# A change to a kernel

A Trainium2 kernel in raw Bass. Each change is traced through the code before it is run; then its result is given, and at the end why.

## The inputs

From the reference program:

~~~python
kernel_name = 'mk_prb_d4_jaxref_r8_e15e8f'
~~~

The reference program's inputs, by name, type and shape:

~~~text
L0_attn_x: float32 [4, 1024, 128]
L0_attn_ln_w: float32 [128]
L0_attn_ln_b: float32 [128]
L0_attn_f_inW: float32 [512, 128]
L0_attn_f_convW: float32 [256, 1, 4]
L0_attn_f_convb: float32 [256]
L0_attn_f_xprojW: float32 [40, 256]
L0_attn_f_dtW: float32 [256, 8]
L0_attn_f_dtb: float32 [256]
L0_attn_f_A_log: float32 [256, 16]
L0_attn_f_Dskip: float32 [256]
L0_attn_f_outW: float32 [128, 256]
L0_attn_b_inW: float32 [512, 128]
L0_attn_b_convW: float32 [256, 1, 4]
L0_attn_b_convb: float32 [256]
L0_attn_b_xprojW: float32 [40, 256]
L0_attn_b_dtW: float32 [256, 8]
L0_attn_b_dtb: float32 [256]
L0_attn_b_A_log: float32 [256, 16]
L0_attn_b_Dskip: float32 [256]
L0_attn_b_outW: float32 [128, 256]
L0_attn_proj_W: float32 [128, 256]
L0_attn_proj_b: float32 [128]
L0_ffn_gate_w: float32 [8, 128]
L0_ffn_gate_b: float32 [8]
L0_ffn_expert_w: float32 [8, 128, 128]
L0_ffn_expert_b: float32 [8, 128]
L1_attn_w_q: float32 [128]
L1_attn_w_k: float32 [128]
L1_attn_w_v: float32 [128]
L1_attn_w_o: float32 [128]
L1_ffn_w1: float32 [8, 512, 128]
L1_ffn_b1: float32 [8, 512]
L1_ffn_w2: float32 [8, 128, 512]
L1_ffn_b2: float32 [8, 128]
L2_attn_W_in: float32 [812, 128]
L2_attn_W_out: float32 [128, 256]
L2_attn_dt_bias: float32 [4]
L2_attn_B_bias: float32 [4, 128]
L2_attn_C_bias: float32 [4, 128]
L2_attn_B_norm_w: float32 [128]
L2_attn_C_norm_w: float32 [128]
L2_attn_D_param: float32 [4]
L2_ffn_weight: float32 [128, 128]
L2_ffn_alpha: float32 [1]
L2_ffn_bias: float32 [128]
L3_attn_W_qkv: float32 [128, 384]
L3_attn_b_qkv: float32 [384]
L3_attn_W_out: float32 [128, 128]
L3_attn_b_out: float32 [128]
L3_ffn_router_w: float32 [8, 128]
L3_ffn_w1: float32 [8, 512, 128]
L3_ffn_b1: float32 [8, 512]
L3_ffn_w2: float32 [8, 128, 512]
L3_ffn_b2: float32 [8, 128]
~~~

## The kernel

This version passes the check below. Parts that the changes do not touch are left out, as marked.

~~~python
import itertools
from contextlib import ExitStack
import numpy as np
import concourse.bass as bass
from concourse import mybir
from concourse.alu_op_type import AluOpType as ALU
ACT = mybir.ActivationFunctionType
F32 = mybir.dt.float32
BF16 = mybir.dt.bfloat16
AX_X = mybir.AxisListType.X
ds = bass.ds
P = 128
B, S, D = 4, 1024, 128
TOK = B * S
NT = TOK // P
CH = 512
# ... lines 17 to 21 left out
        self.sem = k.sem(name)
# ... lines 23 to 32 left out
        self.sem, self.base = k.step_sems[engine], k.step_base[engine]
        self.pos, self.order, self.emitted = {}, [], []
# ... lines 35 to 64 left out
class Kit:
# ... lines 66 to 68 left out
        self.nc, self.ctx, self.ins, self.out = nc, ctx, ins, out
# ... lines 70 to 72 left out
    def sem(self, name):
        return self.ctx.enter_context(self.nc.semaphore(name))
    def sb(self, name, shape, dt=F32, ctx=None):
        return (ctx or self.ctx).enter_context(self.nc.sbuf_tensor(name, shape, dt))
# ... lines 77 to 83 left out
        self.sem, self.next = k.sem(name), 0
# ... lines 85 to 93 left out
def load_stage(k):
    nc, ins = k.nc, k.ins
    k.x_tm = k.sb("x_tm", [P, NT, D])
    k.xnT = k.sb("xnT", [P, TOK])
    k.ident = k.sb("ident", [P, P])
# ... lines 99 to 101 left out
    k.ps = k.ctx.enter_context(nc.psum_tensor("ps", [P, 8, CH], F32))
    k.s_load, k.s_x = k.sem("s_load"), [k.sem(f"s_x{g}") for g in range(NT // 4)]
    steps = Steps(k, "pool", ["ones", "one", "eps", "halfpi", "zero"])
    with nc.Block() as block:
        @block.sync
        def _(sp):
            x = ins["x"].rearrange("b (j p) d -> p (b j) d", p=P)
            for g, loaded in enumerate(k.s_x):
                sp.dma_start(k.x_tm[:, g * 4:g * 4 + 4, :], x[:, g * 4:g * 4 + 4, :]).then_inc(loaded, 16)
                if g == 0:
                    sp.dma_start(k.ident[:], ins["ident"]).then_inc(k.s_load, 16)
# ... lines 113 to 131 left out
def norm_stage(k, tag, src, keep=None, loads=None):
    nc = k.nc
    with ExitStack() as ctx:
        stats = k.sb(f"{tag}_stats", [P, NT, 6], ctx=ctx)
        tmp = k.sb(f"{tag}_tmp", [P, 6, NT], ctx=ctx)
        xn = k.sb(f"{tag}_xn", [P, 2, 4, D], ctx=ctx)
# ... lines 138 to 212 left out
ITEMS = [(d, b) for d in range(2) for b in range(B)]
# ... lines 214 to 216 left out
class Marks:
    def __init__(self, k, name, names):
        self.sem, self.names, self.count = k.sem(name), names, 0
# ... lines 220 to 225 left out
def mamba_weights(k, ctx, E):
    ins = k.ins
    sb = lambda x, shape, dt=F32: k.sb("m_" + x, shape, dt, ctx=ctx)
    W = {"inz": sb("inw_z", [P, 2, DI]), "wk": E["wk"],
# ... lines 230 to 243 left out
    loads = []
# ... lines 245 to 263 left out
def front_stage(k, pad, W, loads, E, gating, rest):
    nc, ins = k.nc, k.ins
    with ExitStack() as ctx:
        sb = lambda x, shape, dt=F32: k.sb("f0_" + x, shape, dt, ctx=ctx)
# ... lines 268 to 271 left out
        rows = sb("rows", [P, 4, 4, D])
        parts, first = NT // 4, 2
        half = NT // 2
        order = [(g, kind) for g in range(parts) for kind in "ab"]
        chain = lambda h: [f"{x}{h}" for x in ("msum", "diff", "m2", "diff2", "var", "mean", "rstd", "part", "var2", "again",
                                               "both")]
        early, late = [f"w{g}{x}" for g, x in order[:2 * first]], [f"w{g}{x}" for g, x in order[2 * first:]]
# ... lines 279 to 286 left out
        with nc.Block() as block:
            @block.sync
            def _(sp):
# ... lines 290 to 301 left out
                sp.wait_ge(W["loaded"], 16 * len(loads))
            @block.vector
            def _(dve):
# ... lines 305 to 332 left out
                def normalize(n):
                    g, kind = order[n]
# ... lines 335 to 375 left out
            def _(act):
# ... lines 377 to 382 left out
                def evacuate(n):
                    g, kind = order[n]
# ... lines 385 to 422 left out
def mamba_stage(k, pad, W, E):
    nc, ins = k.nc, k.ins
    with ExitStack() as ctx:
        sb = lambda x, shape, dt=F32: k.sb("m_" + x, shape, dt, ctx=ctx)
# ... lines 427 to 438 left out
        ps = k.ps
# ... lines 440 to 476 left out
        with nc.Block() as block:
            @block.sync
            def _(sp):
# ... lines 480 to 483 left out
                for n in range(NST):
# ... lines 485 to 489 left out
                    sp.dma_start(rowB[:, n % 4, :], bc[i, s, chunk(i, x)].partition_broadcast(P)).then_inc(s_B[n % 4], 16)
# ... lines 491 to 495 left out
                    sp.dma_start(rowC[:, n % 4, :], bc[i, NS + s, chunk(i, x)].partition_broadcast(P)).then_inc(s_C[n % 4], 16)
# ... lines 497 to 506 left out
            def _(pe):
# ... lines 508 to 515 left out
                def take(bank, sem, count):
                    if reader[bank]:
                        pe.wait_ge(*reader[bank])
                    reader[bank] = (sem, count)
# ... lines 520 to 563 left out
                def project(i, x):
# ... lines 565 to 567 left out
                    first = chunk(i, x).start
# ... lines 569 to 610 left out
            def _(act):
# ... lines 612 to 623 left out
                def rows(i):
# ... lines 625 to 667 left out
                def weights(n):
# ... lines 669 to 674 left out
                def keep(n):
# ... lines 676 to 755 left out
            def _(dve):
# ... lines 757 to 778 left out
                def residual(i, x):
# ... lines 780 to 782 left out
                    first = (ITEMS[i][1] * S + chunk(i, x).start) // P
                    r = k.x_tm[:, first:first + 4, :].rearrange("p t d -> p (t d)")
                    V_LATE.done(dve.tensor_tensor(r, r, ps[:, bankP + 1 - x, :], ALU.add), f"x{x}", i)
                def scan(n):
# ... lines 787 to 796 left out
                    for c in range(HALF):
                        m = n * HALF + c
                        dve.wait_ge(decayed, m + 1)
                        first = carry[:, s, c:c + 1] if x else 0.0
                        dve.tensor_tensor_scan(time(h[:, n % NBUF, c, :]), time(ps[:, bankA + m % 3, :]),
                                               time(dBx[:, n % NBUF, c, :]), first, ALU.mult, ALU.add).then_inc(scanned, 1)
# ... lines 803 to 849 left out
def moe0_weights(k, ctx):
    ins = k.ins
    sb = lambda x, shape, dt=F32: k.sb("e0_" + x, shape, dt, ctx=ctx)
    E = {"wk": sb("conv_w", [P, 2, CONV, DI]), "eb": sb("expert_b", [P, NE]), "projb": sb("proj_b", [P, 1]),
# ... lines 854 to 859 left out
def moe0_stage(k, E, loads):
    nc = k.nc
    with ExitStack() as ctx:
        sb = lambda x, shape, dt=F32: k.sb("e0_" + x, shape, dt, ctx=ctx)
# ... lines 864 to 867 left out
        rows = sb("rows", [P, 4, 4, D])
# ... lines 869 to 871 left out
        back = lambda i: [f"x{i}", f"bn{i}"]
# ... lines 873 to 885 left out
        with nc.Block() as block:
# ... lines 887 to 890 left out
            def _(pe):
                def expert(i, e):
# ... lines 893 to 897 left out
                def back(i):
# ... lines 899 to 1016 left out
HEADS, HD = 16, D // 16
DFF = 4 * D
FT = DFF // P
HALVES = S // CH
PAIRS = [(n, m) for n in range(B) for m in range(n, B)]
NPAIR = HALVES * len(PAIRS)
PER_HALF = NE // HALVES
def expert_pieces():
    first, last = [], []
# ... lines 1026 to 1035 left out
    count = len(PAIRS)
# ... lines 1037 to 1043 left out
def layer1_weights(k, ctx):
    ins = k.ins
    sb = lambda x, shape, dt=F32: k.sb("l1_" + x, shape, dt, ctx=ctx)
    W = {"w": sb("w", [P, 4]), "head": sb("head", [P, P]), "w1": sb("w1", [P, NE, DFF]),
         "w2": sb("w2", [P, NE, FT, D]), "b1": sb("b1", [P, NE, FT]), "b2": sb("b2", [P, NE, D])}
    W["small"], W["expert"] = k.sem("l1_small"), [k.sem(f"l1_expert{e}") for e in range(NE)]
    def loads(sp):
# ... lines 1051 to 1054 left out
        for e, loaded in enumerate(W["expert"]):
            sp.dma_start(W["w1"][:, e, :], ins["L1f_w1T"][:, e, :]).then_inc(loaded, 16)
            sp.dma_start(W["w2"][:, e], ins["L1f_w2T"][:, e]).then_inc(loaded, 16)
            if e == 1:
                sp.dma_start(W["b2"][:], ins["L1f_b2"].partition_broadcast(P)).then_inc(W["small"], 16)
        sp.wait_ge(W["small"], 64)
    return W, loads
def layer1_stage(k, W, loads):
    nc = k.nc
    with ExitStack() as ctx:
        sb = lambda x, shape, dt=F32: k.sb("l1_" + x, shape, dt, ctx=ctx)
        sg, qk, head = sb("signs", [P, 4]), sb("qk", [P, 1]), W["head"]
        NPROD, NATT, NHID, NY = 6, 4, 4, 4
# ... lines 1068 to 1073 left out
        rows = sb("rows", [P, 4, B, D])
        early, late = range(PER_HALF), range(PER_HALF, NE)
# ... lines 1076 to 1078 left out
        order = [(q // len(PAIRS), *PAIRS[q % len(PAIRS)]) for q in range(NPAIR)]
# ... lines 1080 to 1103 left out
        with nc.Block() as block:
# ... lines 1105 to 1204 left out
            def _(pe):
# ... lines 1206 to 1213 left out
                def hidden(e, f):
                    if f == 0:
                        pe.wait_ge(W["expert"][e], 32)
# ... lines 1217 to 1316 left out
def mamba3_gates_stage(k, L):
    nc = k.nc
    with ExitStack() as ctx:
        sb = lambda x, shape, dt=F32: k.sb("g2_" + x, shape, dt, ctx=ctx)
# ... lines 1321 to 1327 left out
        wt, nw, keep = L["ternary"], L["norm_w"], L["keep"]
# ... lines 1329 to 1331 left out
        of = lambda *xs: [f"{x}{u}" for u in range(groups) for x in xs]
# ... lines 1333 to 1351 left out
        eight = lambda x: x.rearrange("p (g n) -> p g n", n=P)
        th_bank = lambda c: (4, 5, 0, 1, 2, 3, 4, 5)[c]
        with nc.Block() as block:
# ... lines 1355 to 1361 stand in the diff
                    if u >= 3:
                        when(pe, V, f"bcn{u - 3}")
                    if u == 2:
# ... lines 1365 to 1495 left out
                step(dve.tensor_tensor(t1[:], t1[:], t3[:], ALU.add), "sp")
# ... lines 1497 to 1563 left out
def mamba3_chunks_stage(k, L):
    nc = k.nc
    with ExitStack() as ctx:
        sb = lambda x, shape, dt=F32: k.sb("c2_" + x, shape, dt, ctx=ctx)
        xs, xns = sb("x", [P, 2, DI2]), sb("xn", [P, 2, P])
# ... lines 1569 to 1782 left out
def layer2_weights(k, ctx):
    ins, s_w = k.ins, k.sem("s_g2_weights")
    sb = lambda x, shape, dt=F32: k.sb("l2_" + x, shape, dt, ctx=ctx)
# ... lines 1786 to 1789 left out
         "keep": sb("keep", [P, NT, H2]), "alpha": sb("alpha", [P, 1])}
    def weights(sp):
        loads = [(L["winT"][:], ins["L2a_winT"]), (L["ternary"][:], ins["L2f_weightT"]),
# ... lines 1793 to 1804 left out
        sp.wait_ge(s_w, 16 * len(loads))
    return L, weights
def layer2(k, L):
    with ExitStack() as ctx:
        sb = lambda x, shape, dt=F32: k.sb("l2_" + x, shape, dt, ctx=ctx)
        L.update({x: sb(x, [P, NT, H2]) for x in ("adt", "cum", "wdiag", "v", "wb", "cend")})
        L.update(weff=sb("weff", [P, D]), winD=sb("winD", [P, H2, HP]), zs=sb("zs", [P, 2, TOK]), bc=sb("bc", [P, NT, 2 * P]),
# ... lines 1812 to 1814 left out
GH = 4
NG = HEADS // GH
NI = B * NG
QT = S // P
COMBO_Q = (0, 1, 2, 0, 1, 0)
COMBO_K = (0, 0, 0, 1, 1, 2)
NCMB = len(COMBO_Q)
RUNS = ((0, 3), (3, 2), (5, 1))
KROWS = NCMB * HD
TILES = [(qc, kt) for qc in range(S // CH) for kt in range((qc + 1) * CH // P)]
NSLOT = 256
NTILE = (2 * TOK + NE * (NSLOT - 1)) // NSLOT
ROWS = NTILE * NSLOT
SLOTS = NI + 2
HROW = (0, 64)
WIDTH = [(qc + 1) * CH - max(qc * CH, kt * P) for qc, kt in TILES]
FIRST_Q = [max(qc * CH, kt * P) for qc, kt in TILES]
DIAG = [g for g, (qc, kt) in enumerate(TILES) if kt * P >= qc * CH]
# ... lines 1833 to 1845 stand in the diff
    for t in range(QT):
        for x in range(0, (t + 1) * P, CH):
            w = min(CH, (t + 1) * P - x)
# ... lines 1849 to 1857 left out
def tiles_of(s):
    return PER_SLOT.get(s, range(0))
# ... lines 1860 to 1864 left out
def ring_tables():
    s_at, t_at = {}, {}
# ... lines 1867 to 1878 left out
    for s in range(SLOTS + 1):
        b = s - 2
        back = 0 <= b < NI
        if 0 <= s - 1 < NI:
            add(s_at, ("Z", s - 1))
        for g in range(GROUPS):
# ... lines 1885 to 1898 left out
            for i in units[1:]:
                add(s_at, ("S", s, i))
            if s == 0 and g == 0:
                add(s_at, ("C",))
            for bb, part in projected(s, g):
                project(bb, part)
            if g == 2 and b >= 1:
                add(s_at, ("X", b - 1, 1))
            if g == 6 and back:
                add(s_at, ("X", b, 0))
            if merged_batch(s) is not None and g in (4, 5):
                add(s_at, ("A", merged_batch(s), g - 4))
            if merged_batch(s) is not None and g in (8, 9):
                add(s_at, ("Y", merged_batch(s), g - 8))
    return s_at, t_at
def attn3_stage(k, R):
    nc, ins = k.nc, k.ins
    with ExitStack() as ctx:
        sb = lambda x, shape, dt=F32: k.sb("a3_" + x, shape, dt, ctx=ctx)
        qs = [sb(f"q{u}", [P, 2, S], BF16) for u in range(4)]
        ks = [sb(f"k{u}", [P, 2, S], BF16) for u in range(4)]
        constsb = sb("consts_bf16", [P, 2, 2, P], BF16)
        mx = sb("mx", [P, 2, 2, 2, QT, 2])
        m = sb("m", [P, 2, 2 * 2 * QT])
        mT, mr = sb("mT", [32, 2, P]), sb("mr", [32, 2, P])
        mp = sb("m_parts", [32, 3, P], BF16)
        pT = sb("pT", [P, 3, GH, CH])
        oT = sb("oT", [P, 2, CH])
# ... lines 1927 to 1941 stand in the diff
        work, hot, tot, incl, pos, seg, pr, cmp, m3, den, slot, tiles, ends, te = (
            spare[:, e - n:e] for e, n in zip(itertools.accumulate(sizes), sizes))
        m3 = m3.rearrange("p (r t) -> p r t", r=3)
        work, hot = (x.rearrange("p (r t e) -> p r t e", r=2, e=NE) for x in (work, hot))
# ... lines 1946 to 1960 stand in the diff
        sums_done, sums_copied = k.sem("a3_sums_done"), k.sem("a3_sums_copied")
        masked, max_done, parts = k.sem("a3_masked"), k.sem("a3_max_done"), k.sem("a3_parts")
        split, inverse, combined = k.sem("a3_split"), k.sem("a3_inverse"), k.sem("a3_combined")
# ... lines 1964 to 1972 left out
        VS = Steps(k, "dve", ["tot", "incl", "t1", "t2", "t3", "ends", "base", "excl", "off", "pos", "mine", "slot", "int",
                              "cmp", "te", "clip", "teint"])
        wide8 = lambda x: x.unsqueeze(2).to_broadcast([P, NT, NE])
        def whole(b):
            return early if b < 2 else late
# ... lines 1978 to 1983 left out
        with nc.Block() as block:
            @block.sync
            def _(sp):
# ... lines 1987 to 1992 left out
                sp.dma_start(seg, ins["segments"].partition_broadcast(P)).then_inc(s_seg, 16)
# ... lines 1994 to 2000 left out
                def stacks(c):
# ... lines 2002 to 2009 left out
                    for r in range(2):
                        for row, w in RUNS:
                            rows = slice(HROW[r] + row * HD, HROW[r] + (row + w) * HD)
                            q = R["qk"][0, c, 0:w, :, 2 * r:2 * r + 2, :].rearrange("c d h s -> (c d) (h s)") if w == 1 else \
                                R["qk"][0, c, 0:w, :, 2 * r:2 * r + 2, :].rearrange("c d h s -> (c d) h s")
                            dst = qs[u][rows].rearrange("p h s -> p (h s)") if w == 1 else qs[u][rows]
                            sp.dma_start(dst, q).then_inc(s_qk[u], 16)
                            kk = R["qk"][1, c, COMBO_K[row], :, 2 * r:2 * r + 2, :].rearrange("d h s -> d (h s)")
                            sp.dma_start(ks[u][rows].rearrange("p h s -> p (h s)"),
                                         kk.unsqueeze(0).to_broadcast([w, HD, 2 * S])).then_inc(s_qk[u], 16)
# ... lines 2020 to 2027 left out
                def load_tile(kt):
                    u = kt % 4
                    if kt >= 4:
                        sp.wait_ge(s_done, s_at["DOWN", kt - 4] + 1)
                    else:
                        sp.wait_ge(R["scattered"], 16 * 2 * NT)
                    e = sp.value_load(R["expert"][0:1, kt:kt + 1], min_val=0, max_val=NE - 1)
                    sp.dma_start(xs[:, u], R["rows"][kt * NSLOT:(kt + 1) * NSLOT, :].rearrange("(a p) d -> p a d", p=P))\
                      .then_inc(s_t[u], 16)
                    sp.dma_start(w1[:, u, :], ins["L3f_w1T"][:, ds(e, 1), :].rearrange("p a n -> p (a n)")).then_inc(s_t[u], 16)
# ... lines 2038 to 2047 stand in the diff
                for s in range(SLOTS):
                    if 0 <= s - 1 < NI:
                        maxima(s - 1)
                    if s == FIRST_SLOT - 1:
                        for kt in range(4):
                            load_tile(kt)
# ... lines 2054 to 2064 stand in the diff
                        sp.wait_ge(s_read, s_at["Y", n, u] + 1)
                        if u == 0:
                            sp.wait_ge(combined, n * 16 + 16)
                        sp.dma_start(out[:, n, 4 * u:4 * u + 4, :], k.x_tm[:, n * 8 + 4 * u:n * 8 + 4 * u + 4, :])\
                          .then_inc(s_out, 16)
                sp.wait_ge(s_out, 16 * 2 * B)
                sp.wait_ge(s_c, 64)
                sp.wait_ge(s_o, 48)
                for u in range(4):
                    sp.wait_ge(s_qk[u], 16 * 4 * len(RUNS) * NI // 4)
# ... lines 2075 to 2081 stand in the diff
                    for t in range(2) if part < 2 else ():
                        n = t_at["P", b, part, t]
                        if n >= 3:
                            pe.wait_ge(t_read, n - 2)
                        pe.matmul(k.ps[:, tbank(n), :], w[:, part, :], k.xnT[:, b * S + t * CH:b * S + t * CH + CH],
                                  start=True, stop=True).then_inc(t_done, 1)
                    if part == 2:
                        bank = take_s("V", b)
                        for t in range(QT):
                            mm = pe.matmul(k.ps[:, bank + t // 4, t % 4 * P:t % 4 * P + P],
                                           k.xnT[:, b * S + t * P:b * S + t * P + P], w[:, 2, :], start=True, stop=True)
# ... lines 2093 to 2099 left out
                def count():
                    bank = take_s("C")
                    when(pe, VR, "hots")
                    all_hot = hot.rearrange("p r t e -> p (r t e)")
                    pe.matmul(k.ps[:, bank, :], k.triu[:], all_hot, start=True, stop=True)
                    pe.matmul(k.ps[:, bank + 1, :], k.ones[:], all_hot, start=True, stop=True).then_inc(s_done, 1)
                def take_s(*key):
                    n = s_at[key]
                    if n >= 2:
                        pe.wait_ge(s_read, n - 1)
                    return sbank(n)
                def score(c, i):
# ... lines 2112 to 2117 left out
                    for j, e in enumerate(es):
                        for r in range(2):
                            rows = slice(HROW[r], HROW[r] + KROWS)
                            mm = pe.matmul(k.ps[:, bank + r, j * w:j * w + w], qs[u][rows, e, t * P:t * P + P],
                                           ks[u][rows, e, x:x + w], start=True, stop=not diag, skip_group_check=True)
                        for half in range(2 if diag else 0):
                            for r in range(2):
                                rows = slice(HROW[r], HROW[r] + 64)
# ... lines 2126 to 2129 left out
                def turn_max(c):
                    bank = take_s("Z", c)
                    pe.wait_ge(max_done, c + 1)
                    pe.transpose(k.ps[0:32, bank, 0:P], m[:, c % 2, :], k.ident[:]).then_inc(s_done, 1)
                def scoreT(c, g, i):
# ... lines 2135 to 2141 left out
                    for j, e in enumerate(es):
                        for r in range(2):
                            rows = slice(HROW[r], HROW[r] + KROWS + 3)
                            mm = pe.matmul(k.ps[:, tbank(n + r), j * w:j * w + w], ks[u][rows, e, kt * P:kt * P + P],
                                           qs[u][rows, e, q0:q0 + w], start=True, stop=True, skip_group_check=True)
                            if j == len(es) - 1:
                                mm.then_inc(t_done, 1)
                def sums(c, g):
# ... lines 2150 to 2152 left out
                    if c % NG == 0 and g == 0:
                        pe.wait_ge(s_read, s_at["V", c // NG] + 1)
                        pe.wait_ge(turned_one, 1)
                    if g in DIAG:
                        pe.wait_ge(masked, c * len(DIAG) + DIAG.index(g) + 1)
                    else:
                        pe.wait_ge(t_read, after_t(c, g))
                    for hd in range(GH):
                        mm = pe.matmul(k.ps[32 * hd:32 * hd + HD + 1, bankO, CH - w:CH], R["v"][:, c, kt, hd, :],
# ... lines 2162 to 2164 left out
                def turn_sums(c, half):
                    bank = take_s("X", c, half)
                    pe.wait_ge(sums_copied, 2 * c + half + 1)
                    for t in range(4):
                        mm = pe.transpose(k.ps[:, bank, t * P:t * P + P], oT[:, half, t * P:t * P + P], k.ident[:])
                    mm.then_inc(s_done, 1)
                def turn_rows(kt):
# ... lines 2172 to 2178 stand in the diff
                    pe.wait_ge(t_read, n - 2)
                    pe.wait_ge(s_read, s_at["XT", kt] + 1)
                    for f in range(HALF_F):
                        col = (x * HALF_F + f) * P
                        mm = pe.matmul(k.ps[:, tbank(n), f * NSLOT:(f + 1) * NSLOT], w1[:, kt % 4, col:col + P],
                                       xT[:, kt % 4, :], start=True, stop=True, skip_group_check=True)
                    mm.then_inc(t_done, 1)
                def down(kt):
                    bank = take_s("DOWN", kt)
                    pe.wait_ge(t_read, t_at["UP", kt, 1] + 1)
                    for a in range(2):
                        for f in range(FT):
                            mm = pe.matmul(k.ps[:, bank, a * P:a * P + P], h[:, kt % 4, f, a * P:a * P + P],
                                           w2[:, kt % 4, f, :], start=f == 0, stop=f == FT - 1, skip_group_check=True)
                    mm.then_inc(s_done, 1)
                def turn_out(bb, u):
                    bank = take_s("A", bb, u)
                    pe.wait_ge(s_read, s_at["X", bb * NG + NG - 1, 1] + 1)
                    for t in range(4):
                        pe.transpose(k.ps[:, bank, t * P:t * P + P],
                                     att[:, bb % 2, u * 4 + t].rearrange("p g n -> p (g n)"), k.ident[:])
                    for t in range(4):
                        mm = pe.transpose(k.ps[0:NE + 1, bank + 1, t * P:t * P + P], R["cw"][:, bb * 8 + u * 4 + t, :],
                                          k.ident[:])
                    mm.then_inc(s_done, 1)
                def out_project(bb, u):
                    bank = take_s("Y", bb, u)
                    pe.wait_ge(s_o, 48)
                    pe.wait_ge(s_read, s_at["A", bb, u] + 1)
# ... lines 2208 to 2219 left out
                for s in range(SLOTS + 1):
                    f, b = s, s - 2
                    front, back = f < NI, 0 <= b < NI
# ... lines 2223 to 2261 left out
            def _(act):
                def project(b, part):
                    f = whole(b)
                    if part < 2:
                        n, x = part, "qk"[part]
                        for t in range(2):
# ... lines 2268 to 2271 left out
                            if t == 0 and b == 2:
                                act.wait_ge(R["scattered"], 16 * 2 * NT)
                            act.activation(f[:, n, t * CH:t * CH + CH], k.ps[:, tbank(u), :], ACT.Identity,
                                           bias=bcol[:, n:n + 1], scale=(float(HD) ** -0.5, 1.0)[n]).then_inc(t_read, 1)
# ... lines 2276 to 2287 left out
                def out(c, half):
                    act.wait_ge(sums_done, c * GROUPS + (4, GROUPS)[half])
                    if c > 0:
                        act.wait_ge(s_done, s_at["X", c - 1, half] + 1)
# ... lines 2292 to 2303 left out
                def gelu(kt, x):
                    n = t_at["UP", kt, x]
                    act.wait_ge(t_done, n + 1)
                    if kt >= 4:
                        act.wait_ge(s_done, s_at["DOWN", kt - 4] + 1)
# ... lines 2309 to 2337 left out
            def _(dve):
                dve.tensor_scalar(bcol[:, 0:1], bcol[:, 0:1], float(HD) ** -0.5, None, ALU.mult).then_inc(bias_scaled, 1)
                dve.memset(k.ps[:, bankO, :], 0.0).then_inc(o_zero, 1)
                dve.memset(R["v"][:, :, :, :, HD:], 1.0).then_inc(turned_one, 1)
# ... lines 2342 to 2354 left out
                def values(b):
# ... lines 2356 to 2361 left out
                    add.then_inc(s_read, 1)
# ... lines 2363 to 2365 left out
                def route():
# ... lines 2367 to 2369 left out
                    dve.sem_inc(s_read, 1)
# ... lines 2371 to 2386 left out
                def slots():
# ... lines 2388 to 2404 left out
                    dve.sem_inc(s_read, 1)
                    step(VS, dve.tensor_tensor(pos, pos, hot.rearrange("p r t e -> p (r t) e"), ALU.mult), "mine")
                    step(VS, dve.tensor_reduce(slot, pos, AX_X, ALU.add), "slot")
                    step(VS, dve.tensor_scalar(R["slot"][:], slot, -1.0, None, ALU.add), "int")
# ... lines 2409 to 2412 left out
                    step(VS, dve.tensor_copy(R["expert"][:], te), "teint")
# ... lines 2414 to 2417 left out
                def largest(c, i):
# ... lines 2419 to 2421 left out
                    bank = arrived("S", c, i)
                    src = k.ps[:, bank:bank + 2, 0:len(es) * w].rearrange("p r (e k) -> p r e k", k=w)
                    dve.tensor_reduce(mx[:, c % 2, :, es[0]:es[0] + len(es), t, x // CH], src, AX_X, ALU.max)\
                       .then_inc(s_read, 1)
                def turned_max(c):
# ... lines 2427 to 2429 left out
                    dve.tensor_scalar(mT[:, c % 2, :], k.ps[0:32, bank, 0:P], -1.0, None, ALU.mult).then_inc(s_read, 1)
                def norm(c, half):
                    i = next(n_i)
                    bank = arrived("X", c, half)
                    o = k.ps[:, bank, :].rearrange("p (t h n) -> p t h n", t=4, h=GH)
                    if c > 0:
                        dve.wait_ge(s_read, s_at["X", c - 1, half] + 1)
                    dve.reciprocal(rs[:, half], o[:, :, :, HD]).then_inc(inverse, 1)
                    dve.wait_ge(inverse, i)
                    if c % NG == 0 and half == 0 and c >= 2 * NG:
                        dve.wait_ge(s_done, s_at["A", c // NG - 2, 1] + 1)
                    dst = att[:, c // NG % 2, half * 4:half * 4 + 4, c % NG].rearrange("p t (h n) -> p t h n", h=GH)
                    dve.tensor_tensor(dst, o[:, :, :, 0:HD], rs[:, half].unsqueeze(3).to_broadcast([P, 4, GH, HD]),
                                      ALU.mult).then_inc(s_read, 1)
                def rows_turned(kt):
# ... lines 2445 to 2456 stand in the diff
                        dve.wait_ge(s_done, s_at["Y", bb - 1, u] + 1)
                    dve.tensor_copy(aT[:, u, :], k.ps[:, bank, :])
                    dve.tensor_copy(cT[:, u, :], k.ps[0:NE + 1, bank + 1, :]).then_inc(s_read, 1)
                def residual(bb, u):
                    bank = arrived("Y", bb, u)
                    x = k.x_tm[:, bb * 8 + u * 4:bb * 8 + u * 4 + 4, :].rearrange("p t d -> p (t d)")
                    if last.get(bb * 8):
                        dve.wait_ge(*last[bb * 8])
# ... lines 2465 to 2471 stand in the diff
                        for j in range(n * 8, n * 8 + 8):
# ... lines 2473 to 2479 stand in the diff
                rest(0)
                rest_low(0)
                route()
                values(0)
                dve.wait_ge(mx_zero, 1)
                for s in range(SLOTS + 1):
                    first, b = s, s - 2
                    bb = merged_batch(s)
                    if 0 <= s - 1 < NI:
                        turned_max(s - 1)
                    for g in range(GROUPS):
                        units = range(sum(SHARE[:g]), sum(SHARE[:g + 1])) if first < NI else ()
                        for i in units[:1]:
                            largest(first, i)
                        for j, kt in enumerate(tiles_of(s)):
# ... lines 2495 to 2498 left out
                        for i in units[1:]:
                            largest(first, i)
# ... lines 2501 to 2511 left out
                        if g == 6 and 0 <= b < NI:
                            norm(b, 0)
                        if bb is not None and g in (4, 5):
# ... lines 2515 to 2528 stand in the diff
                    for r in range(2):
                        pool.memset(ks[u][HROW[r] + 32:HROW[r] + 64, :, :], 1.0).then_inc(ready, 1)
                        pool.wait_ge(ready, 2 * u + r + 1)
                pool.wait_ge(s_c, 64)
                pool.tensor_copy(constsb[:], consts[:]).then_inc(ready, 1)
                n_p = itertools.count(1)
                def split_max(c):
# ... lines 2536 to 2541 left out
                    if c >= 2:
                        pool.wait_ge(masked, (c - 1) * len(DIAG))
                    pool.wait_ge(s_read, s_at["Z", c] + 1)
# ... lines 2545 to 2550 left out
                    pool.tensor_copy(mp[:, 2, :], mr[:, 1, :]).then_inc(parts, 1)
                def causal(c, g):
                    pool.wait_ge(t_read, after_t(c, g))
# ... lines 2554 to 2568 stand in the diff
                    if 0 <= s - 1 < NI:
                        split_max(s - 1)
                    if s < 2:
                        for i in range(4 if s == 0 else 0, len(SU)):
                            pool.wait_ge(s_read, s_at["S", s, i] + 1)
                            scatter(1)
                    if s >= 2:
                        pool.wait_ge(parts, min(s, NI))
# ... lines 2577 to 2595 stand in the diff
    with ExitStack() as ctx:
# ... lines 2597 to 2605 stand in the diff
        ins, s_w = k.ins, k.sem("l3_weights")
        def weights(sp):
# ... lines 2608 to 2619 stand in the diff
    f = np.float32
    return {"ident": np.eye(P, dtype=f), "triu": (i[:, None] <= i[None, :]).astype(f),
            "maskneg": np.where(i[:, None] > i[None, :], f(NEG), f(0)),
            "maskneg_q": np.where(i[:, None] < i[None, :], f(NEG), f(0)),
            "strict": (i[:, None] < i[None, :]).astype(f),
            "shift": (i[:, None] == i[None, :] + 1).astype(f),
# ... lines 2626 to 2632 stand in the diff
    for d in "fb":
        g = lambda q: a[f"L0a_{d}_{q}"]
        w.update({f"L0a_{d}_inWT": g("inW").T, f"L0a_{d}_convW": g("convW")[:, 0, :].T,
                  f"L0a_{d}_xprojT": g("xprojW").T, f"L0a_{d}_dtWT": g("dtW").T,
# ... lines 2637 to 2643 left out
    w["L1a_w"] = np.stack([a[f"L1a_w_{q}"] for q in "qkvo"])
# ... lines 2645 to 2650 left out
    w["L2a_norm_w"] = np.stack([a["L2a_B_norm_w"], a["L2a_C_norm_w"]])
    w["L2a_head_bias"] = np.stack([a["L2a_B_bias"], a["L2a_C_bias"]])
# ... lines 2653 to 2656 left out
    w["L3a_wqkv"] = np.stack([turn(wq[:, 0]), turn(wq[:, 1]), wq[:, 2].reshape(D, D)], axis=1)
    w["L3a_bqkv"] = np.stack([turn(bq[0]), turn(bq[1]), bq[2].reshape(D)])
# ... lines 2659 to 2664 left out
    w["L0a_ln"] = np.stack([a["L0a_ln_w"], a["L0a_ln_b"]])
    return w
def layers012(k):
    with ExitStack() as outer:
        E, rest = moe0_weights(k, outer)
        with ExitStack() as ctx:
            pad = k.sb("pad", [P, B * ROW], ctx=ctx)
            W, loads = mamba_weights(k, ctx, E)
            gating = [(E["gw"], k.ins["L0f_gateT"]), (E["gb"], k.ins["L0f_gate_b"].partition_broadcast(P)),
                      (E["iota"], k.ins["iota"].partition_broadcast(P))]
            front_stage(k, pad, W, loads, E, gating, rest)
            mamba_stage(k, pad, W, E)
        with ExitStack() as mid:
            L, weights = layer2_weights(k, mid)
            with ExitStack() as ctx:
                W, loads = layer1_weights(k, ctx)
                moe0_stage(k, E, loads)
                layer1_stage(k, W, weights)
            layer2(k, L)
# ... lines 2684 to 2690 stand in the diff
        layer3(k)
def host_arrays(inputs):
    a = {n.replace("_attn_", "a_").replace("_ffn_", "f_"): np.asarray(v) for n, v in inputs.items()}
    t = {"x": a["L0a_x"]}
    return {n: np.ascontiguousarray(v) for n, v in {**t, **layouts(a), **constants()}.items()}
def kernel(**inputs):
# ... lines 2697 to 2700 left out
    ins = {n: nc.dram_tensor(f"in_{n}", a.shape, mybir.dt.from_np(a.dtype), kind="ExternalInput").ap()
           for n, a in arrays.items()}
    out = nc.dram_tensor("out", (B, S, D), F32, kind="ExternalOutput").ap()
# ... lines 2704 to 2706 left out
~~~

## The check

Each version is built for the chip and then run in the instruction-level simulator with its race detector on. The run must end, and the outputs must be finite and agree with the reference within bounds. A version can fail by a data race, a semaphore race, a deadlock, NaN or inf, wrong values, a read of memory that it has not written, or a refusal by the build. The simulator fills memory that was never written with NaN and refuses most reads of bytes that still belong to an earlier tile.

## Change 1, to the kernel above

~~~diff
--- before.py
+++ after.py
@@ -1355,7 +1355,7 @@
             @block.sync
             def _(sp):
                 for kt in range(NTILE):
-                    sp.dma_start(k.rows[kt * NSLOT:(kt + 1) * NSLOT, :], k.ins["zero_rows"]).then_inc(k.rows_zero, 16)
+                    sp.dma_start(k.rows[kt * NSLOT:(kt + 1) * NSLOT, :], k.ins["zero_rows"][kt * NSLOT:(kt + 1) * NSLOT, :]).then_inc(k.rows_zero, 16)
             @block.tensor
             def _(pe):
                 def x(u):
@@ -1833,13 +1833,15 @@
 GROUPS = len(TILES)
 SHARE = (2, 2, 1, 1, 2, 2, 2, 2, 2, 2, 1, 1)
 BURST = 4
-FIRST_SLOT, LAST_SLOT = 3, 12
+FIRST_SLOT, LAST_SLOT = 3, 16
 PROJECT = {1: 1, 5: 2, 9: 3}
 PARTS = 7
 PER_SLOT = {s: range((s - FIRST_SLOT) * NTILE // (LAST_SLOT + 1 - FIRST_SLOT),
                      (s + 1 - FIRST_SLOT) * NTILE // (LAST_SLOT + 1 - FIRST_SLOT))
             for s in range(FIRST_SLOT, LAST_SLOT + 1)}
-GATHER = {LAST_SLOT + 1 + n: n for n in range(B)}
+COMBINE = {6: 0, 8: 1, 10: 2, 11: 3}
+ROW_W = D + 1
+NY = 6
 SCATTER = (2, 2, 2, 2, 4, 4, 4, 4, 2, 1, 1, 0)
 HALF_F = FT // 2
 def score_units():
@@ -1927,15 +1929,18 @@
         rs = sb("rs", [P, 2, 4, GH])
         att = sb("att", [P, 2, QT, NG, GH * HD])
         w1, w2, b1 = sb("w1", [P, 4, DFF]), sb("w2", [P, 4, FT, D]), sb("b1", [P, 4, FT])
-        xs, xT = sb("xs", [P, 4, 2, D]), sb("xT", [P, 4, NSLOT])
-        h, ys = sb("h", [P, 4, FT, NSLOT]), sb("y", [P, 2, 2, D])
-        consts = xs[:, 0:2]
+        xs, xT = sb("xs", [P, 4, 2, ROW_W]), sb("xT", [P, 4, NSLOT])
+        h = sb("h", [P, 4, FT, NSLOT])
+        consts = xs[:, 0:2, :, 0:D]
         wo, b2 = sb("w_out", [P, D]), sb("b2", [NE + 1, D])
         aT, cT = sb("aT", [P, 2, CH]), sb("cT", [NE + 1, 2, CH])
         w, bcol, bv = R["w"], R["bcol"], R["bv"]
         gw, iota, kk = R["gw"], R["iota"], R["kk"]
         early = w2[:].rearrange("p a f d -> p (a f d)").rearrange("p (n s) -> p n s", n=2)
-        late = R["xn"][:, 0:2 * QT, :].rearrange("p t d -> p (t d)").rearrange("p (n s) -> p n s", n=2)
+        flat_xn = R["xn"][:].rearrange("p t d -> p (t d)")
+        late = flat_xn[:, 0:2 * S].rearrange("p (n s) -> p n s", n=2)
+        ys = flat_xn[:, 2 * S:2 * S + NY * 2 * D].rearrange("p (n a d) -> p n a d", n=NY, a=2)
+        got = flat_xn[:, 0:4 * S].rearrange("p (m r j d) -> p m r j d", m=2, r=2, d=D)
         part_of = [sb(f"part{n}", [P, 3, S], BF16) for n in range(2)]
         spare = h[:].rearrange("p a f n -> p (a f n)")
         sizes = [2 * NT * NE] * 6 + [NT * NE, NTILE * NE, 3 * NT, NT, 2 * NT, NE, NE, NTILE]
@@ -1946,15 +1951,15 @@
         tot, incl = (x.rearrange("p (e n) -> p e n", e=NE) for x in (tot, incl))
         pos = pos.rearrange("p (n e) -> p n e", e=NE)
         pr, cmp = pr.rearrange("p (t e) -> p t e", e=NE), cmp.rearrange("p (t e) -> p t e", e=NE)
-        got = R["xn"]
         bankO, bankT, bankS = 0, 1, 4
         s_at, t_at = ring_tables()
         s_c, s_o = k.sem("a3_consts"), k.sem("a3_out_weights")
         s_qk = [k.sem(f"a3_stacks{u}") for u in range(4)]
         s_m = [k.sem(f"a3_max{u}") for u in range(4)]
         s_t = [k.sem(f"a3_tile{u}") for u in range(4)]
-        s_y = [k.sem(f"a3_y_stored{u}") for u in range(2)]
-        s_g = [k.sem(f"a3_gathered{u}") for u in range(2)]
+        s_y = [k.sem(f"a3_y_put{u}") for u in range(NY)]
+        s_g = [k.sem(f"a3_back{u}") for u in range(2)]
+        numbered = k.sem("a3_rows_numbered")
         ready = k.sem("a3_constants_ready")
         s_done, s_read = k.sem("a3_scores_done"), k.sem("a3_scores_read")
         t_done, t_read = k.sem("a3_turned_done"), k.sem("a3_turned_read")
@@ -2038,10 +2043,13 @@
                     sp.dma_start(b1[:, u, :], ins["L3f_b1T"][:, ds(e, 1), :].rearrange("p a t -> p (a t)")).then_inc(s_t[u], 16)
                     sp.dma_start(w2[:, u, :, :], ins["L3f_w2T"][:, ds(e, 1), :, :].rearrange("p a t n -> p (a t) n"))\
                       .then_inc(s_t[u], 16)
-                def store_tile(kt):
-                    sp.wait_ge(s_read, s_at["DOWN", kt] + 1)
-                    sp.dma_start(R["out_rows"][kt * NSLOT:(kt + 1) * NSLOT, :].rearrange("(a p) d -> p a d", p=P),
-                                 ys[:, kt % 2]).then_inc(s_y[kt % 2], 16)
+                def bring(n):
+                    if n >= 2:
+                        sp.wait_ge(combined, (n - 1) * 16)
+                    for r in range(2):
+                        first = r * TOK + n * S
+                        sp.dma_start(got[:, n % 2, r], R["out_rows"][first:first + S, :].rearrange("(j p) d -> p j d", p=P))\
+                          .then_inc(s_g[n % 2], 16)
                 store(0)
                 for c in range(3):
                     stacks(c)
@@ -2054,11 +2062,14 @@
                     for kt in tiles_of(s):
                         if kt + 4 < NTILE:
                             load_tile(kt + 4)
-                        store_tile(kt)
                     if s in PROJECT:
                         store(PROJECT[s])
                     if 3 <= s + 2 < NI:
                         stacks(s + 2)
+                for u in range(NY):
+                    sp.wait_ge(s_y[u], 32 * len(range(u, NTILE, NY)))
+                for n in range(B):
+                    bring(n)
                 out = k.out.rearrange("b (j p) d -> p b j d", p=P)
                 for n in range(B):
                     for u in range(2):
@@ -2075,7 +2086,7 @@
                     sp.wait_ge(s_m[u], 16 * 6 * NI // 4)
                     sp.wait_ge(s_t[u], 16 * 4 * len(range(u, NTILE, 4)))
                 for u in range(2):
-                    sp.wait_ge(s_y[u], 16 * len(range(u, NTILE, 2)))
+                    sp.wait_ge(s_g[u], 16 * 2 * 2)
             @block.tensor
             def _(pe):
                 def project(b, part):
@@ -2172,7 +2183,7 @@
                     bank = take_s("XT", kt)
                     pe.wait_ge(s_t[kt % 4], 16 * 4 * (kt // 4 + 1))
                     for a in range(2):
-                        mm = pe.transpose(k.ps[:, bank, a * P:a * P + P], xs[:, kt % 4, a, :], k.ident[:])
+                        mm = pe.transpose(k.ps[:, bank, a * P:a * P + P], xs[:, kt % 4, a, 0:D], k.ident[:])
                     mm.then_inc(s_done, 1)
                 def up(kt, x):
                     n = t_at["UP", kt, x]
@@ -2445,12 +2456,13 @@
                     bank = arrived("XT", kt)
                     if kt >= 4:
                         dve.wait_ge(t_done, t_at["UP", kt - 4, 1] + 1)
+                    dve.tensor_copy(R["back"][:, 2 * kt:2 * kt + 2], xs[:, kt % 4, :, D])
                     dve.tensor_copy(xT[:, kt % 4, :], k.ps[:, bank, 0:NSLOT]).then_inc(s_read, 1)
                 def down_done(kt):
                     bank = arrived("DOWN", kt)
-                    if kt >= 2:
-                        dve.wait_ge(s_y[kt % 2], 16 * (kt // 2))
-                    dve.tensor_copy(ys[:, kt % 2].rearrange("p a d -> p (a d)"), k.ps[:, bank, 0:2 * D]).then_inc(s_read, 1)
+                    if kt >= NY:
+                        dve.wait_ge(s_y[kt % NY], 32 * (kt // NY))
+                    dve.tensor_copy(ys[:, kt % NY].rearrange("p a d -> p (a d)"), k.ps[:, bank, 0:2 * D]).then_inc(s_read, 1)
                 def out_turned(bb, u):
                     bank = arrived("A", bb, u)
                     if bb > 0:
@@ -2465,7 +2477,7 @@
                     dve.tensor_tensor(x, x, k.ps[:, bank, :], ALU.add).then_inc(s_read, 1)
                     last[bb * 8] = (s_read, s_at["Y", bb, u] + 1)
                 def combine(n):
-                    dve.wait_ge(s_g[n % 2], 16 * 2 * 8 * (n // 2 + 1))
+                    dve.wait_ge(s_g[n % 2], 16 * 2 * (n // 2 + 1))
                     for r in range(2):
                         if r == 0 and last.get(n * 8):
                             dve.wait_ge(*last[n * 8])
@@ -2473,7 +2485,7 @@
                             if r == 1:
                                 dve.wait_ge(combined, n * 16 + j - n * 8 + 1)
                             x = k.x_tm[:, j, :]
-                            dve.scalar_tensor_tensor(out=x, in0=got[:, (n % 2) * 16 + r * 8 + j - n * 8, :],
+                            dve.scalar_tensor_tensor(out=x, in0=got[:, n % 2, r, j - n * 8, :],
                                                      scalar=R["cwr"][:, r, j:j + 1], in1=x, op0=ALU.mult, op1=ALU.add)\
                                .then_inc(combined, 1)
                     last[n * 8] = (combined, n * 16 + 16)
@@ -2515,14 +2527,14 @@
                             out_turned(bb, g - 4)
                         if bb is not None and g in (8, 9):
                             residual(bb, g - 8)
+                        if s == SLOTS - 1 and g in COMBINE:
+                            combine(COMBINE[g])
                     if first < NI:
                         dve.wait_ge(s_read, s_at["S", first, len(SU) - 1] + 1)
                         if first >= 2:
                             dve.wait_ge(s_done, s_at["Z", first - 2] + 1)
                         dve.tensor_reduce(m[:, first % 2, :], mx[:, first % 2].rearrange("p r e t x -> p (r e t) x"),
                                           AX_X, ALU.max).then_inc(max_done, 1)
-                    if s - 1 in GATHER:
-                        combine(GATHER[s - 1])
             @block.gpsimd
             def _(pool):
                 for u in range(4):
@@ -2554,15 +2566,24 @@
                     tri = pT[:, g % 3, :, 0:P]
                     pool.affine_select(out=tri, in_=tri, pattern=[[0, GH], [1, P]], base=0, channel_multiplier=-1,
                                        compare_op=ALU.is_ge, fill=0.0).then_inc(masked, 1)
-                def gather(n, j, r):
-                    pool.indirect_dma_start(got[:, (n % 2) * 16 + r * 8 + j, :], None, R["out_rows"],
-                                            bass.IndirectOffsetOnAxis(ap=R["slot"][:, r * NT + n * 8 + j:r * NT + n * 8 + j + 1],
-                                                                      axis=0)).then_inc(s_g[n % 2], 16)
-                scattering, gathering = itertools.count(), itertools.count()
+                def put(kt):
+                    pool.wait_ge(s_read, s_at["DOWN", kt] + 1)
+                    for a in range(2):
+                        pool.indirect_dma_start(R["out_rows"], bass.IndirectOffsetOnAxis(
+                            ap=R["back"][:, 2 * kt + a:2 * kt + a + 1], axis=0), ys[:, kt % NY, a, :], None)\
+                            .then_inc(s_y[kt % NY], 16)
+                scattering = itertools.count()
                 def scatter(times):
                     for n in itertools.islice(scattering, times):
+                        if n == NT:
+                            pool.wait_ge(R["scattered"], 16 * NT)
+                            pool.tensor_scalar(R["xn"][:, :, D], R["xn"][:, :, D], float(TOK), None, ALU.add)\
+                                .then_inc(numbered, 1)
+                            pool.wait_ge(numbered, 2)
                         pool.indirect_dma_start(R["rows"], bass.IndirectOffsetOnAxis(ap=R["slot"][:, n:n + 1], axis=0),
                                                 R["xn"][:, n % NT, :], None).then_inc(R["scattered"], 16)
+                pool.tensor_copy(R["xn"][:, :, D], R["ids"][:]).then_inc(numbered, 1)
+                pool.wait_ge(numbered, 1)
                 pool.wait_ge(k.rows_zero, 16 * NTILE)
                 when(pool, VS, "int")
                 for s in range(SLOTS):
@@ -2577,19 +2598,16 @@
                         for g in range(GROUPS):
                             if g in DIAG:
                                 causal(s - 2, g)
-                            elif s == 2 or s in GATHER:
+                            elif s == 2:
                                 pool.wait_ge(t_read, after_t(s - 2, g))
                             if s == 2:
                                 scatter(SCATTER[g])
-                            if s in GATHER:
-                                n = GATHER[s]
-                                if n == 0 and g == 0:
-                                    for u in range(2):
-                                        pool.wait_ge(s_y[u], 16 * len(range(u, NTILE, 2)))
-                                if n >= 2 and g == 0:
-                                    pool.wait_ge(combined, (n - 1) * 16)
-                                for x in itertools.islice(gathering, 1 if g in DIAG else 2):
-                                    gather(n, x % 16 // 2, x % 2)
+                            for j, kt in enumerate(tiles_of(s - 1)):
+                                if g == 4 + j and s < LAST_SLOT + 1:
+                                    put(kt)
+                            for j, kt in enumerate(tiles_of(s)):
+                                if g == 8 + j and s == LAST_SLOT:
+                                    put(kt)
         for x in (VR, VS):
             x.close()
 def layer3(k):
@@ -2597,9 +2615,10 @@
         dram = lambda x, shape, dt=F32: k.nc.dram_tensor(x, shape, dt, kind="Internal").ap()
         sb = lambda x, shape, dt=F32: k.sb("l3_" + x, shape, dt, ctx=ctx)
         R = {"qk": dram("qk_parts", (2, NI, 3, HD, GH, S), BF16), "rows": k.rows,
-             "out_rows": dram("expert_out", (ROWS, D)), "v": sb("v", [P, NI, QT, GH, HD + 1]), "xn": sb("xn", [P, NT, D]),
+             "out_rows": dram("expert_out", (2 * TOK + ROWS, D)), "v": sb("v", [P, NI, QT, GH, HD + 1]), "xn": sb("xn", [P, NT, ROW_W]),
              "cw": sb("cw", [P, NT, NE + 1]), "cwr": sb("cwr", [P, 2, NT]),
-             "slot": sb("slot", [P, 2 * NT], mybir.dt.uint32), "expert": sb("expert", [P, NTILE], mybir.dt.int32),
+             "slot": sb("slot", [P, 2 * NT], mybir.dt.uint32), "ids": sb("ids", [P, NT]),
+             "back": sb("back", [P, 2 * NTILE], mybir.dt.uint32), "expert": sb("expert", [P, NTILE], mybir.dt.int32),
              "w": sb("wqkv", [P, 3, P]), "bcol": sb("bias", [P, 2]), "bv": sb("bias_v", [P, P]),
              "gw": sb("router", [P, NE]), "iota": sb("iota", [P, NE]), "kk": sb("tile_numbers", [P, NTILE]),
              "scattered": k.sem("l3_scattered")}
@@ -2608,12 +2627,12 @@
             loads = [(R["w"][:], ins["L3a_wqkv"]), (R["bcol"][:], ins["L3a_bqkv"][0:2, :].rearrange("r p -> p r")),
                      (R["bv"][:], ins["L3a_bqkv"][2, :].partition_broadcast(P)), (R["gw"][:], ins["L3f_routerT"]),
                      (R["iota"][:], ins["iota"].partition_broadcast(P)),
-                     (R["kk"][:], ins["tile_numbers"].partition_broadcast(P))]
+                     (R["kk"][:], ins["tile_numbers"].partition_broadcast(P)), (R["ids"][:], ins["token_ids"])]
             with k.nc.allow_non_contiguous_dma(reason="two columns"):
                 for dst, src in loads:
                     sp.dma_start(dst, src).then_inc(s_w, 16)
             sp.wait_ge(s_w, 16 * len(loads))
-        norm_stage(k, "n3", k.x_tm, keep=R["xn"], loads=weights)
+        norm_stage(k, "n3", k.x_tm, keep=R["xn"][:, :, 0:D], loads=weights)
         attn3_stage(k, R)
 def constants():
     i = np.arange(P)
@@ -2626,7 +2645,8 @@
             "corner": ((i[:, None] == 0) & (i[None, :] == P - 1)).astype(f),
             "keep": np.repeat((np.arange(NT) % CPB != CPB - 1)[:, None], H2, axis=1).astype(f), "iota": (np.arange(8) - 8).astype(f),
             "segments": np.tile((np.arange(2 * NT) > 0).astype(f), NE), "tile_numbers": np.arange(NTILE).astype(f),
-            "zero_rows": np.zeros((NSLOT, D), f),
+            "zero_rows": np.concatenate([np.zeros((ROWS, D), f), 2 * TOK + np.arange(ROWS, dtype=f)[:, None]], axis=1),
+            "token_ids": (np.arange(NT)[None, :] * P + i[:, None]).astype(f),
             "head_blocks": (i[:, None] // 8 == i[None, :] // 8).astype(f)}
 def layouts(a):
     w = {}
@@ -2684,7 +2704,7 @@
 def build(nc, ins, out):
     with ExitStack() as ctx:
         k = Kit(nc, ctx, ins, out)
-        k.rows = nc.dram_tensor("expert_rows", (ROWS, D), F32, kind="Internal").ap()
+        k.rows = nc.dram_tensor("expert_rows", (ROWS, ROW_W), F32, kind="Internal").ap()
         k.rows_zero = k.sem("rows_zero")
         load_stage(k)
         layers012(k)
~~~

### Trace

1. Hunks in order.
 - `zero_rows` is sliced per tile.
 - `LAST_SLOT` goes 12 to 16; `COMBINE`, `ROW_W` = 129 and `NY` = 6 are new; `GATHER` goes.
 - `xs` is 129 wide; `ys` and `got` become views of `R["xn"]`; `consts` is a cut of `xs`.
 - `s_y` has 6 semaphores; `s_g` is recounted; `numbered` is new.
 - Sync loses `store_tile` and gains `bring`, with waits on `s_y` and `s_g`.
 - The PE transpose takes columns `0:D`.
 - DVE fills `R["back"]`; `down_done` uses six slots; `combine` has new counts, indices and position.
 - Pool loses `gather` and gains `put`, id columns and a wait inside `scatter`.
 - `out_rows` grows, `xn` is 129 wide, `ids` and `back` are new, `norm_stage` gets a cut `keep`.
 - Constants and `k.rows` follow.

2. Sizes. NT = 32, TOK = 4096. The host iota has 8 entries, so NE = 8 is taken. NTILE = (8192 + 2040)//256 = 39 and ROWS = 9984. `R["xn"]` is 32 x 129 = 4128 floats per partition. `late` is [0, 2048), `ys` is [2048, 3584) and `got` is [0, 4096), all inside. The separate `y` of 2048 bytes is freed. The additions are 32 B in `xs`, 128 B in `xn`, 128 B for `ids` and 312 B for `back`, 600 B in all, so SBUF use falls.

3. Do row numbers reach every row before they are read? `zero_rows` is [9984, 129], column 128 holding 8192 + row. Slice `kt` is 256 x 129, matching `k.rows`. Pool waits `k.rows_zero` at 16 * 39 before it scatters. Real tokens overwrite their row with `ids` = t*128 + p, and the second round adds 4096. Thus `back` lies in 0..8191 for tokens and 8192..18175 for padding, below the 18176 rows of `out_rows`. All values are exact in fp32.

4. Is the id column written safely? Pool does `tensor_copy(R["xn"][:, :, D], R["ids"][:])`, then `pool.wait_ge(numbered, 1)` before any scatter. `ids` is loaded inside `weights`, whose wait uses `len(loads)`, in the earlier stage. At n = 32, `pool.wait_ge(R["scattered"], 16 * NT)` asks for 512, the sum of exactly the 32 DMAs issued so far. The in-place add increments `numbered` to 2 and is awaited. The earlier scatters have finished reading the column, and the later ones see the sum. Both operands are SBUF, which GpSimd may use.

5. `scatter` source and destination are now both 129 wide, and `load_tile` brings 129 columns into `xs[:, u]`. The transpose cuts `0:D`, so the id stays out of the matmul. `consts` keeps shape [P, 2, 2, 128]; the printed `consts[:]` copy accepts it. The hidden constant loads cannot be judged further.

6. New DVE read: `dve.tensor_copy(R["back"][:, 2 * kt:2 * kt + 2], xs[:, kt % 4, :, D])`. Has the row DMA arrived? `arrived("XT", kt)` follows the PE transpose, which waited `s_t` at 64 per use, all four DMAs. Can `load_tile(kt + 4)` overwrite `xs` first? It waits for DOWN of `kt`; DOWN follows UP, which waits `s_read` of XT, raised by the next DVE copy. The Trainium skill's PSUM page calls the VectorE queue strict FIFO, so the unsignalled copy lies ahead of the signalling one. The fp32 to uint32 cast is a VectorE copy, and rows a*128 + p match `xs[p, a]`.

7. `ys` ring. First trips: kt 0..5 have no wait. kt = 6 waits `s_y[0]` at 32, both halves of `put(0)`. kt = 38 uses slot 2 and waits 192, the six earlier tiles 2, 8, 14, 20, 26, 32. `put(kt)` runs only after DOWN `kt` was copied, so no later increment can fill an earlier count. The two DMAs of one put share a semaphore, but only the full 32 is ever awaited, as the DMA page requires. `back` was written earlier on DVE than the copy whose `s_read` the put awaits.

8. Does `ys` collide with `xn` still being scattered? The first `down_done` depends on `load_tile(0)`, which waits `R["scattered"]` at 16 * 2 * NT = 1024, all scatters. `late` is guarded by the same count on ScalarE at b = 2.

9. Are all puts issued? Tiles per slot are two or three over slots 3..16. In Pool slots 4..16 the tiles of slot s-1 are put at g = 4 + j. Slot 16 also puts its own tiles 36, 37, 38 at g = 8, 9, 10. No tile is missed or doubled: `s < LAST_SLOT + 1` stops slot 17 from repeating.

10. Can the slot-16 puts deadlock? Pool at g = 8 waits for DOWN 36 before it issues `causal(14, 9)`, and PE's `sums(14, 9)` needs that mask. A cycle exists if DOWN 36 is queued behind those sums. The lines that place DOWN within a slot are left out. A place at g = 7 with a shift per j would put it ahead, but that is not shown. This remains open, with no cycle visible.

11. In earlier slots, DVE at slot s waits for puts of tiles at least two slots back, which Pool issues in slot s-1 or earlier. Pool's needs there include `t_read` and DOWN of earlier slots, and these waits point backward.

12. `bring`. Sync waits `s_y[u]` at 32 times 7, 7, 7, 6, 6, 6 (39 tiles), so all DRAM rows have landed and `ys` has been read before `got` covers it. Rows 0..8191 are all written, one per token and choice. `first = r * TOK + n * S` with `(j p)` gives token n*1024 + j*128 + p, the numbering of `ids`. For `late`, DVE work of slot 9 lies ahead of the DOWN copies that lead to the final puts; the remaining readers are in lines left out.

13. Counts: `s_g[0]` gets 32 from n = 0 and 32 from n = 2. `combine(0)` waits 32 and `combine(2)` waits 64. `bring(2)` waits `combined` at 16, the end of `combine(0)`, and `bring(3)` waits 32. Hence two brings never mix in one count. The final wait of 64 matches.

14. Does `COMBINE` in slot 17 wait on sync, which waits on it? Sync's slot loop ends with slot 17, where neither `maxima` nor a tile remains. `bring(0)` and `bring(1)` need only the puts; `bring(2)` needs `combine(0)` at g = 6, ahead of `combine(2)` at g = 10. `combine(3)` at g = 11 needs `combine(1)`. No cycle. The output loop comes afterward and waits `combined` and Y as before.

15. Order on `x_tm`: `X` for c = 15 half 1 is in slot 18, so residual 3 falls after `combine(3)` and waits `last[24]` at 64. Batches 0 to 2 have their residual earlier, and `combine` waits `last`. Output n = 3 waits Y(3, u), after both additions.

16. Removed waits: the Pool `s_y` and `combined` waits served `gather`, and `bring` carries both. The Pool `t_read` waits served to pace gathers. `keep=R["xn"][:, :, 0:D]` is an access pattern; slicing one is ordinary.

17. Weighing: the riskiest new access is `bring` writing over `ys` and reading scattered DRAM rows, closed by `sp.wait_ge(s_y[u], 32 * len(range(u, NTILE, NY)))`. The residue is the unseen place of DOWN in slot 16, a possible deadlock. The forecast is a pass.

Verdict before the run: it passes the check (chance of passing: 81 in 100).

### Result

The version passed the check. It also gave the right result on a Trainium2 chip.

## Why change 1 passed

A near version failed with a data race:

~~~text
RaceCondition: Single-core race (core 0)
WRITE(expert_out) without proper synchronization with prior op WRITE(expert_out) that updates a3_y_put3 to 16, but this WRITE only waited on a3_y_put3 >= 0. Both are SDMA packets (numbered per (queue, engine) ring, over the whole run, in the order their producers registered them): prior is packet #70 on SWDGE queue 0 (qPoolDynamic) engine 15; current is packet #78 on SWDGE queue 0 (qPoolDynamic) engine 15: same ring (engine 15), but no packet from #70 up to (not including) #78 carries DMB or WB, and a bit on the later packet itself orders nothing before it. Remedy: DMB or WB on the earlier pac [cut]
[cut]
~~~

From that version to this one:

~~~diff
--- before.py
+++ after.py
@@ -1356,5 +1356,5 @@
             def _(sp):
                 for kt in range(NTILE):
-                    sp.dma_start(k.rows[kt * NSLOT:(kt + 1) * NSLOT, :], k.ins["zero_rows"]).then_inc(k.rows_zero, 16)
+                    sp.dma_start(k.rows[kt * NSLOT:(kt + 1) * NSLOT, :], k.ins["zero_rows"][kt * NSLOT:(kt + 1) * NSLOT, :]).then_inc(k.rows_zero, 16)
             @block.tensor
             def _(pe):
@@ -2616,5 +2616,5 @@
         sb = lambda x, shape, dt=F32: k.sb("l3_" + x, shape, dt, ctx=ctx)
         R = {"qk": dram("qk_parts", (2, NI, 3, HD, GH, S), BF16), "rows": k.rows,
-             "out_rows": dram("expert_out", (2 * TOK + NSLOT, D)), "v": sb("v", [P, NI, QT, GH, HD + 1]), "xn": sb("xn", [P, NT, ROW_W]),
+             "out_rows": dram("expert_out", (2 * TOK + ROWS, D)), "v": sb("v", [P, NI, QT, GH, HD + 1]), "xn": sb("xn", [P, NT, ROW_W]),
              "cw": sb("cw", [P, NT, NE + 1]), "cwr": sb("cwr", [P, 2, NT]),
              "slot": sb("slot", [P, 2 * NT], mybir.dt.uint32), "ids": sb("ids", [P, NT]),
@@ -2646,5 +2646,5 @@
             "keep": np.repeat((np.arange(NT) % CPB != CPB - 1)[:, None], H2, axis=1).astype(f), "iota": (np.arange(8) - 8).astype(f),
             "segments": np.tile((np.arange(2 * NT) > 0).astype(f), NE), "tile_numbers": np.arange(NTILE).astype(f),
-            "zero_rows": np.concatenate([np.zeros((NSLOT, D), f), 2 * TOK + np.arange(NSLOT, dtype=f)[:, None]], axis=1),
+            "zero_rows": np.concatenate([np.zeros((ROWS, D), f), 2 * TOK + np.arange(ROWS, dtype=f)[:, None]], axis=1),
             "token_ids": (np.arange(NT)[None, :] * P + i[:, None]).astype(f),
             "head_blocks": (i[:, None] // 8 == i[None, :] // 8).astype(f)}
~~~

The easiest thing to break was the DRAM destination of the padding rows in `put`. Every row of a tile is written, including rows no token filled, at the number in its column 128.

In the near version each tile received the same 256-row `zero_rows`, numbered `2 * TOK + np.arange(NSLOT)`. An empty row at the same place in two tiles therefore named the same row of `expert_out`. `put` waits only for its own tile's `DOWN`, and the `ys` slot waits cover only tiles `NY` = 6 or more earlier, so puts of neighbouring tiles can be in flight together.

The message fits this: a WRITE follows the first DMA of a put counted on `a3_y_put3`, with that semaphore awaited only at 0. The later tile is not named; likely it follows closely, since the packets are #70 and #78 of one ring. Within one tile the two halves have distinct numbers.

This version fills from `2 * TOK + np.arange(ROWS)` and slices `[kt * NSLOT:(kt + 1) * NSLOT, :]`. Padding gets 8192 to 18175, one number per row, inside 18176 rows, while tokens get 0 to 8191. No two puts share a destination. The deciding rule, stated by the message and the DMA page, is that one ring does not order two writes.

The trace in hindsight. Step 3 came nearest: it gives column 128 as 8192 + row and the range 8192 to 18175. It tested bounds and exactness, and never asked whether two puts could write the same DRAM row. Step 7 orders the SBUF slots, not those rows. So the pass was reached without its main risk. The sums hold: 39 tiles, 600 B added, `s_y` at 32 * 7 or 32 * 6, `s_g` at 64.

Step 10 left the place of DOWN open; the run shows no deadlock there. Steps 5, 12 and 15 lean on left-out lines (constant loads, readers of `late`, `merged_batch`), and step 16's reason for the old `t_read` waits is a guess.

To carry over. When a gather becomes a scatter by indices carried in the data, check that padding rows also get distinct destinations across all scatters that no semaphore wait separates, even if nobody reads those rows.
